# A change to a kernel

A Trainium2 kernel in raw Bass. Each change is traced through the code before it is run; then its result is given, and at the end why.

## The inputs

The reference program's inputs, by name, type and shape:

~~~text
L0_attn_x: float32 [2, 2048, 256]
L0_attn_ln1_w: float32 [256]
L0_attn_ln1_b: float32 [256]
L0_attn_q_w: float32 [64, 256]
L0_attn_q_b: float32 [64]
L0_attn_k_w: float32 [64, 256]
L0_attn_k_b: float32 [64]
L0_attn_v_w: float32 [256, 256]
L0_attn_v_b: float32 [256]
L0_attn_o_w: float32 [256, 256]
L0_attn_o_b: float32 [256]
L0_attn_ln2_w: float32 [256]
L0_attn_ln2_b: float32 [256]
L0_attn_f1_w: float32 [1024, 256]
L0_attn_f1_b: float32 [1024]
L0_attn_f2_w: float32 [256, 1024]
L0_attn_f2_b: float32 [256]
L0_ffn_gate_w: float32 [8, 256]
L0_ffn_w1: float32 [8, 1024, 256]
L0_ffn_b1: float32 [8, 1024]
L0_ffn_w2: float32 [8, 256, 1024]
L0_ffn_b2: float32 [8, 256]
L0_c: float32 [2, 256]
L0_wmod: float32 [256, 1536]
~~~

## The kernel

This version passes the check below. Parts that the changes do not touch are left out, as marked.

~~~python
from contextlib import ExitStack
import numpy as np
import concourse.bass as bass
from concourse import mybir
F32 = mybir.dt.float32
F32R = mybir.dt.float32r
BF16 = mybir.dt.bfloat16
I32 = mybir.dt.int32
U32 = mybir.dt.uint32
ALU = mybir.AluOpType
ACT = mybir.ActivationFunctionType
AX_X = mybir.AxisListType.X
P = 128
LN_EPS = 1e-5
ATTN_EPS = 1e-6
DVE_ROUND = 67
POOL_ROUND = 9
def adaln_moe_program(nc, x, c, wmod, wqk, qk_b, ln1_w, ln1_b, v_w, v_b, o_w, o_b, ln2_w, ln2_b,
                      f1, f1_b, f2, f2_b, gate, w1, b1, w2, b2, out):
    B, N, D = x.shape
    KD = D // P
    H = f1.shape[-1]
    MH = H // P
    E = w1.shape[0]
    T = B * N
    TT = 2
    NT = B * TT
    GB = TT * P
    GW = NT * P
    NG = N // GB
    NF = wqk.shape[-1] // 2
# ... lines 32 to 39 stand in the diff
        def sb(name, shape, dt=F32):
            return ctx.enter_context(nc.sbuf_tensor(name, shape, dt))
        at = {}
        def sb_marked(name, shape, dt=F32):
            t = sb(name, shape, dt)
            at[name] = nc.sbuf_base - int(np.prod(shape[1:])) * 4
            return t
        def sb_over(name, shape, under, off=0):
            return nc.alloc_sbuf_tensor_at(name, shape, F32, offset=at[under] + off)
# ... lines 49 to 54 left out
        up_hi = [sb(f"up_hi{s}", [P, KD, H], F32R) for s in (0, 1)]
        up_lo = [sb_marked(f"up_lo{s}", [P, KD, H], F32R) for s in (0, 1)]
# ... lines 57 to 68 left out
        gb_bc = sb("gb_bc", [P, 2, D])
# ... lines 70 to 74 left out
        b1_cur = sb("b1_cur", [P, MH])
        b2_cur = sb("b2_cur", [P, D])
        ones = sb("ones", [P, P])
        ident = sb("ident", [P, P])
# ... lines 79 to 82 left out
        slot_base = sb("slot_base", [P, E])
        neg_half = sb("neg_half", [P, NT])
        xa = sb("xa", [P, NT, D])
        hob = sb("hob", [P, NT, D])
        xn1 = sb("xn1", [P, NT, D])
        xt1_hi, xt1_lo = (sb(f"xt1_{s}", [P, KD, GW], F32R) for s in ("hi", "lo"))
        xt2_hi = sb_marked("xt2_hi", [P, KD, GW], F32R)
# ... lines 90 to 96 stand in the diff
        val = sb("val", [P, NT, DV])
        state = sb("state", [P, B, DV])
        h2 = sb("h2", [P, NT, D])
        xn2 = sb("xn2", [P, NT, D])
# ... lines 101 to 103 left out
        act_hi = sb_marked("act_hi", [P, MH, GW], F32R)
        act_lo = sb_marked("act_lo", [P, MH, GW], F32R)
        RING = 4
# ... lines 107 to 123 left out
        place = sb("place", [P, NT, E])
        place2 = sb("place2", [P, 2, NT, E])
        pos = sb("pos", [P, 2 * NT])
# ... lines 127 to 151 stand in the diff
        v_raw = x2[:, 0:2, :]
        o_raw = x2[:, 2:4, :]
        wqk_raw = res[:, 0, :].rearrange("p (k n) -> p k n", k=KD)
        wvo_raw = hob[:, 0:2, :]
        rep = sb_over("rep", [P, 8, P], "xt2_hi")
        cvec = sb("cvec", [P, KD, B])
        csig = sb("csig", [P, KD, B])
        TP = [bank("tp0"), bank("tp1")]
        AT = [bank("at0"), bank("at1"), bank("at2")]
        FF = [bank("ff0"), bank("ff1")]
        YP = bank("yp")
        mod_bank = [TP[0], TP[1], FF[0], FF[1], FF[0], FF[1]]
# ... lines 164 to 171 stand in the diff
                s[name] = sem(name)
            return s[name]
        for name in """ld_c ld_mod ld_mod_rest ld_vec ld_attn ld_ffn ld_first ld_rows consts mod_w mod_c silu_e silu_rep mod_mm mod_copied mod_ready
                prep_vec wvo_mm wvo_raw_ready wprep ffn_bias ffn_bias_mm bias_ready first_hi first_set pool_step dve_step
# ... lines 176 to 189 left out
        def alone(eng):
            eng.sem_inc(s["passed"], 1)
        def group_of(src, b, g):
            return src.rearrange("b (g t p) d -> b g p t d", t=TT, p=P)[b, g]
        def bc(ap, shape):
            return ap.broadcast_to(shape)
# ... lines 196 to 204 stand in the diff
            wmod_in = wmod.rearrange("(k p) n -> p k n", p=P)
            sp.dma_start(cvec[:], c).then_inc(s["ld_c"], 16)
# ... lines 207 to 248 left out
            store_x2(NG - 2)
            load_residual(NG - 1)
            store_x2(NG - 1)
            sp.wait_ge(s["h3_ready"], NG)
            sp.wait_ge(s["res_ready"], NG)
# ... lines 254 to 280 stand in the diff
            def product(dst, lhs, rhs, chunks):
                last = None
                for k in range(chunks):
                    lh, ll = lhs(k)
                    rh, rl = rhs(k)
                    pe.matmul(dst, lh, rh, start=(k == 0), stop=False)
# ... lines 287 to 293 stand in the diff
            def mod_products(n, b):
                for k in range(KD):
                    last = pe.matmul(mod_bank[2 * n + b][:], rep[:, B * k + b, :], wmod_raw[:, k, 512 * n:512 * n + 512],
                                     start=(k == 0), stop=(k == KD - 1))
                last.then_inc(s["mod_mm"], 1)
# ... lines 299 to 301 left out
            for k in range(KD):
                for n in range(KD):
                    last = pe.matmul(FF[1][:, D * k:D * k + D], v_raw[:, n, P * k:P * k + P], o_raw[:, n, :],
                                     start=(n == 0), stop=(n == KD - 1))
            last.then_inc(s["wvo_mm"], 1)
            pe.wait_ge(s["ld_vec"], 16 * 5)
            for k in range(KD):
                last = pe.matmul(YP[:, D:D + 1], wqk_raw[:, k, :], vec[:, LN1B.start + k:LN1B.start + k + 1],
# ... lines 310 to 314 left out
            for k in range(KD):
                last = pe.matmul(YP[:, 0:D], rep[:, 6 + k, :], o_raw[:, k, :], start=False, stop=(k == KD - 1))
            last.then_inc(s["wvo_mm"], 1)
# ... lines 318 to 321 left out
            def ffn_bias():
                pe.wait_ge(s["ld_ffn"], 16 * 6)
                for m in range(MH):
                    for k in range(KD):
                        last = pe.matmul(YP[:, F1B.start + m:F1B.start + m + 1], raw_up[:, k, P * m:P * m + P],
                                         vec[:, LN2B.start + k:LN2B.start + k + 1], start=(k == 0), stop=(k == KD - 1))
                last.then_inc(s["ffn_bias_mm"], 1)
            def transpose_group(src, banks, done):
                for k in range(KD):
                    for t in range(NT):
                        last = pe.transpose(banks[k][:, P * t:P * t + P], src[:, t, P * k:P * k + P], ident[:])
                    last.then_inc(s[done], 1)
# ... lines 334 to 345 left out
            def t3(g, A):
# ... lines 347 to 349 left out
                else:
                    pe.wait_ge(s["h2_ready"], NG)
                    pe.wait_ge(s["state_ready"], NG * B)
                transpose_group(h3, TP, "t3_done")
            def queries_keys(a):
                pe.wait_ge(s["t1_hi"], a * KD + KD)
                pe.wait_ge(s["t1_lo"], a * KD + KD)
                product(AT[0][:], lambda k: (wqk_hi[:, k, :], wqk_lo[:, k, :]),
                        lambda k: (xt1_hi[:, k, :], xt1_lo[:, k, :]), KD).then_inc(s["qk_done"], 1)
            def route(g):
                pe.wait_ge(s["t3_copied"], g * KD + KD)
                pe.wait_ge(s["x2_ready"], g * B + B)
                for t in range(NT):
                    for k in range(KD):
                        last = pe.matmul(YP[:, E * t:E * t + E], h3t[:, k, P * t:P * t + P], gate_sb[:, k, :],
                                         start=(k == 0), stop=(k == KD - 1))
                last.then_inc(s["gate_done"], 1)
            def values(a):
                for j in range(2):
                    for t in (2 * j, 2 * j + 1):
                        tok = slice(P * t, P * t + P)
                        last = product(AT[1 + j][:, D * (t % 2):D * (t % 2) + D],
# ... lines 372 to 374 left out
            def ffn_up(f, chunks, first=False):
                for m in chunks:
# ... lines 377 to 381 left out
                    hid = slice(P * m, P * m + P)
# ... lines 383 to 426 left out
            def carry(a, b):
                for t in range(TT):
                    last = pe.matmul(carry_bank[b][:, 0:DV], kt[:, TT * b + t, :], val[:, TT * b + t, :],
                                     start=(t == 0), stop=(t == TT - 1))
                last.then_inc(s["kv_done"], 1)
# ... lines 432 to 499 left out
            with pe.Fori(2, NG - 1) as i:
                iteration(i, True, True, True, True)
            iteration(NG - 1, True, True, True, False)
# ... lines 503 to 550 stand in the diff
            def step(ins):
# ... lines 552 to 558 stand in the diff
            def normed(kind, n, src, dst):
                act.wait_ge(s[SHIFTED[kind]], n + 1)
                for t in range(NT):
                    last = act.activation(dst[:, t, 0:D], src[:, t, 0:D], ACT.Identity, bias=shift[kind][:, t:t + 1],
                                          scale=rstd[kind][:, t:t + 1])
                    if t == TT - 1:
                        last.then_inc(s[NORMED[kind]], 1)
                last.then_inc(s[NORMED[kind]], 1)
# ... lines 567 to 584 left out
            def mod_copies(n):
                for b in range(B):
                    act.wait_ge(s["mod_mm"], 2 * n + b + 1)
                    act.activation(mod[:, b, 2 * n:2 * n + 2, :].rearrange("p j d -> p (j d)"), mod_bank[2 * n + b][:],
                                   ACT.Copy).then_inc(s["mod_copied"], 1)
# ... lines 590 to 593 left out
            def head(hi, banks, done, sem_out, base):
                for k in range(KD):
                    act.wait_ge(s[done], base + k + 1)
                    act.activation(hi[:, k, :], banks[k][:], ACT.Copy).then_inc(s[sem_out], 1)
            def gelu(f, chunks):
                for m in chunks:
                    act.wait_ge(s["ff1_done"], f * MH + m + 1)
                    act.wait_ge(s["act_split"], f * MH + max(0, m - RING + 1))
# ... lines 602 to 604 left out
            def iteration(i, A, F, G, NEXT, first=False):
# ... lines 606 to 610 left out
                if A:
                    act.wait_ge(s["elu_min"], i + 1)
                    act.activation(elu[:], elu[:], ACT.Exp).then_inc(s["elu_exp"], 1)
# ... lines 614 to 646 left out
                if A:
                    act.wait_ge(s["ff1_done"], i * MH)
# ... lines 649 to 656 left out
            iteration(NG - 1, True, True, True, False)
            iteration(NG, False, True, True, False)
            act.wait_ge(s["ld_first"], 32)
            act.activation(up_hi[0][:], first_up[:], ACT.Copy).then_inc(s["first_hi"], 1)
            act.activation(down_hi[0][:], first_down[:], ACT.Copy).then_inc(s["first_hi"], 1)
# ... lines 662 to 709 stand in the diff
            step(V.memset(kz[:], 0.0))
            step(V.memset(val[:, :, D:DV], 1.0))
            step(V.memset(neg_half[:], -0.5))
            step(V.memset(ones_bf[:], 1.0))
            step(V.memset(h3[:, :, META:ROW], 0.0))
# ... lines 715 to 729 left out
            for n, src in enumerate((LN1B, VB)):
                for k in range(KD):
                    V.tensor_scalar(rep[:, 4 + 2 * n + k, :], ones[:], vec[:, src.start + k:src.start + k + 1], None,
                                    ALU.mult).then_inc(s["prep_vec"], 1)
            def norm_stats(kind, n, src):
# ... lines 735 to 742 left out
                V.tensor_scalar(neg_mean[kind][:], mv[kind][:, :, 0], -1.0, None, ALU.mult).then_inc(s[VE[kind]], 1)
                V.tensor_scalar(ve[kind][:], mv[kind][:, :, 1], LN_EPS, None, ALU.add).then_inc(s[VE[kind]], 1)
# ... lines 745 to 758 left out
            def modulate(rows_, n, normed, one_plus, shift_row, done):
# ... lines 760 to 764 left out
                for b in range(B):
                    part = rows_[:, TT * b:TT * b + TT, 0:D]
                    last = V.tensor_tensor(part, part, mod[:, b, shift_row:shift_row + 1, :].broadcast_to([P, TT, D]),
                                           ALU.add)
                last.then_inc(s[done], 1)
            stats_x(0)
            for b in range(B):
                dve.wait_ge(s["mod_mm"], b + 1)
                step(V.tensor_copy(mod[:, b, SA, :], mod_bank[b][:, 0:D]))
                V.tensor_scalar(mod[:, b, CA, :], mod_bank[b][:, D:2 * D], 1.0, None, ALU.add).then_inc(s["mod_ready"], 1)
            def floor_gate(row, scratch, done):
# ... lines 776 to 782 left out
                V.scalar_tensor_tensor(g, g, 0.25, scratch, ALU.max, ALU.mult).then_inc(s[done], 1)
# ... lines 784 to 933 left out
            def iteration(i, A, F, G, NEXT, first=False):
# ... lines 935 to 953 left out
                if first:
                    dve.wait_ge(s["ffn_bias_mm"], 1)
                    V.tensor_tensor(f1b[:], f1b[:], YP[:, F1B], ALU.add).then_inc(s["bias_ready"], 1)
# ... lines 957 to 1011 left out
            with dve.Fori(2, NG - 1) as i:
                base[0] = (i - 2) * DVE_ROUND
                iteration(i, True, True, True, True)
            assert steps[0] - start == DVE_ROUND, steps[0] - start
            base[0] = (NG - 4) * DVE_ROUND
# ... lines 1017 to 1103 stand in the diff
            G_ = nc.gpsimd
            steps = [0]
            base = [0]
            def step(ins):
                steps[0] += 1
# ... lines 1109 to 1115 stand in the diff
            step(G_.memset(below[:], 1.0))
            step(G_.memset(pad_rows[:], 0.0))
            settle()
            step(G_.affine_select(out=ident[:], in_=ident[:], compare_op=ALU.not_equal, fill=1.0, base=0,
# ... lines 1120 to 1123 left out
            step(G_.affine_select(out=below[:], in_=below[:], compare_op=ALU.is_gt, fill=0.0, base=0,
                                  pattern=[[1, P]], channel_multiplier=-1))
            step(G_.iota(expert_id[:], pattern=[[1, E]], base=0, channel_multiplier=0,
                         allow_small_or_imprecise_dtypes=True))
            step(G_.iota(slot_base[:], pattern=[[CAP, E]], base=0, channel_multiplier=0,
# ... lines 1129 to 1135 stand in the diff
            G_.memset(e2[:], 0.0).then_inc(s["pads_ready"], 1)
            pool.drain().then_inc(s["consts"], 1)
            def power(kind, n):
# ... lines 1139 to 1144 left out
            def modulate(dst, one_plus, shift, done):
# ... lines 1146 to 1149 left out
                for b in range(B):
                    part = dst[:, TT * b:TT * b + TT, 0:D]
                    last = G_.tensor_tensor(part, part, mod[:, b, shift:shift + 1, :].broadcast_to([P, TT, D]), ALU.add)
                last.then_inc(s[done], 1)
# ... lines 1154 to 1169 left out
            def residual(a):
# ... lines 1171 to 1178 left out
                G_.tensor_tensor(res[:], res[:], h2[:], ALU.add).then_inc(s["res_ready"], 1)
            def load_up(e):
                G_.dma_start(raw_up[:], w1[e].rearrange("(k p) n -> p k n", p=P)).then_inc(s["up_loaded"], 16)
            def load_down(e):
                G_.dma_start(raw_down[:], w2[e].rearrange("(m p) n -> p m n", p=P)).then_inc(s["down_loaded"], 16)
            def iteration(i, A, F, G, NEXT, first=False):
# ... lines 1185 to 1199 left out
                if G and not F:
                    pool.wait_ge(s["gate_done"], NG)
# ... lines 1202 to 1204 left out
            pool.wait_ge(s["dve_step"], 7)
# ... lines 1206 to 1222 left out
            iteration(NG, False, True, True, False)
            pool.wait_ge(s["act_split"], NG * MH)
            load_down(1)
            iteration(NG + 1, False, False, True, False)
# ... lines 1227 to 1232 stand in the diff
                                      bass.IndirectOffsetOnAxis(ap=skip_u[:, 0:1], axis=0),
                                      pad_rows[:, t, 0:D], None, bounds_check=T - 1, oob_is_err=False,
                                      compute_op=ALU.add).then_inc(s["summed"], 16)
            pool.wait_ge(s["first_set"], 2)
            G_.memset(e2[:], 0.0).then_inc(s["down_ready"], 1)
# ... lines 1238 to 1247 stand in the diff
                        .then_inc(s["down_hi_ready"], 1)
                    pool.wait_ge(s["up_ready"], e + 2)
                    alone(pool)
# ... lines 1251 to 1254 left out
                    G_.tensor_tensor(down_lo[o][:], raw_down[:], down_hi[o][:].bitcast(F32), ALU.subtract) \
                        .then_inc(s["down_ready"], 1)
# ... lines 1257 to 1272 stand in the diff
def kernel(**inputs):
    import concourse.bacc as bacc
# ... lines 1275 to 1313 left out
~~~

## The check

Each version is built for the chip and then run in the instruction-level simulator with its race detector on. The run must end, and the outputs must be finite and agree with the reference within bounds. A version can fail by a data race, a semaphore race, a deadlock, NaN or inf, wrong values, a read of memory that it has not written, or a refusal by the build. The simulator fills memory that was never written with NaN and refuses most reads of bytes that still belong to an earlier tile.

## Change 1, to the kernel above

~~~diff
--- before.py
+++ after.py
@@ -32,8 +32,8 @@
     DV = D + 2
     META = D
     ROW = D + 8
-    TR = 2 * P
-    CAP = T + TR
+    TWO, THREE = 2, 3
+    CAP = T + THREE * P
     assert B == 2 and KD == 2 and MH == 8 and E == 8 and 2 * NF == P and NG >= 4
     slots = nc.dram_tensor("slots", (E * CAP, ROW), F32, kind="Internal").ap()
     with ExitStack() as ctx:
@@ -90,7 +90,7 @@
         xt2_lo = sb("xt2_lo", [P, KD, GW], F32R)
         h3t = raw_up[:, 0, :].rearrange("p (k n) -> p k n", k=KD)
         probs = raw_up[:, 1, 0:2 * 384].rearrange("p (b n) -> p b n", b=B)
-        elu = sb("elu", [P, GW])
+        elu = sb_marked("elu", [P, GW])
         qk = sb("qk", [P, GW])
         kz = sb("kz", [P, GW])
         kt = sb("kt", [P, NT, P])
@@ -127,25 +127,26 @@
         pos_u = sb("pos_u", [P, 2 * NT], U32)
         next_slot = sb("next_slot", [P, E])
         token = sb("token", [P, NT])
-        cnt_f = sb("cnt_f", [P, 3, E])
-        cnt_i = sb("cnt_i", [P, 3, E], I32)
-        table = sb("table", [P, 3, E], I32)
-        rows = hob[:, :, :].rearrange("p t d -> p (t d)")[:, 0:2 * ROW].rearrange("p (t r) -> p t r", t=2)
-        pad_rows = sb("pad_rows", [P, 2, ROW])
+        COUNT, PAIRS, ODD, UNITS, ALL, HALF = range(6)
+        cnt_f = sb("cnt_f", [P, 6, E])
+        cnt_i = sb("cnt_i", [P, 4, E], I32)
+        table = sb("table", [P, 4, E], I32)
+        rows = hob[:, :, :].rearrange("p t d -> p (t d)")[:, 0:THREE * ROW].rearrange("p (t r) -> p t r", t=THREE)
+        pad_rows = sb("pad_rows", [P, THREE, ROW])
         skip_u = sb("skip_u", [P, 1], U32)
-        meta = sb("meta", [P, 2, 8])
+        meta = sb("meta", [P, THREE, 8])
         cur_e = sb("cur_e", [P, 1])
-        is_e = sb("is_e", [P, 2, 2])
-        w_two = sb("w_two", [P, 2, 2])
-        w_row = sb("w_row", [P, 2])
-        tok_u = sb("tok_u", [P, 2], U32)
-        g_row = xn2[:, 0:2, :]
-        y = xn1[:, 0:2, :]
-        r_ring = h2[:, :, :].rearrange("p t d -> p (t d)").rearrange("p (r n) -> p r n", n=TR)
-        r_hi = act_hi[:, :, 0:TR]
-        r_lo = act_lo[:, :, 0:TR]
-        rt_hi = xt1_hi[:, :, 0:TR]
-        rt_lo = xt1_lo[:, :, 0:TR]
+        is_e = sb("is_e", [P, THREE, 2])
+        w_two = sb("w_two", [P, THREE, 2])
+        w_row = sb("w_row", [P, THREE])
+        tok_u = sb("tok_u", [P, THREE], U32)
+        g_row = xn2[:, 0:THREE, :]
+        y = xn1[:, 0:THREE, :]
+        r_ring = sb_over("r_ring", [P, RING, THREE * P], "elu")
+        r_hi = act_hi[:, :, 0:THREE * P]
+        r_lo = act_lo[:, :, 0:THREE * P]
+        rt_hi = xt1_hi[:, :, 0:THREE * P]
+        rt_lo = xt1_lo[:, :, 0:THREE * P]
         wmod_raw = sb_over("wmod_raw", [P, KD, 6 * D], "act_lo")
         first_up = sb_over("first_up", [P, KD, H], "up_lo0")
         first_down = sb_over("first_down", [P, MH, D], "down_lo0")
@@ -164,8 +165,8 @@
         F1B = slice(D + 8, D + 8 + MH)
         down_bank = [FF[0], FF[1], AT[0], YP]
         carry_bank = [TP[1], YP]
-        up_bank = [FF[0], FF[1], AT[0], AT[1]]
-        y_bank = [YP, AT[2]]
+        up_bank = {TWO: [FF[0], FF[1], AT[0], AT[1]], THREE: [FF[0], FF[1], AT[0]]}
+        y_bank = [YP, AT[2], AT[1]]
         s = {}
         def S(name):
             if name not in s:
@@ -196,9 +197,20 @@
         def flat(ap):
             return ap
         def pad(eng, e):
-            n = eng.value_load(table[0:1, 0, e:e + 1], min_val=0, max_val=T)
-            eng.dma_start(slots[bass.ds(n + e * CAP, TR), :].rearrange("(s p) r -> p s r", p=P),
+            n = eng.value_load(table[0:1, COUNT, e:e + 1], min_val=0, max_val=T)
+            eng.dma_start(slots[bass.ds(n + e * CAP, THREE * P), :].rearrange("(s p) r -> p s r", p=P),
                           pad_rows[:]).then_inc(s["padded"], 16)
+        def expert(eng, e):
+            pairs = eng.value_load(table[0:1, PAIRS, bass.ds(e, 1)], min_val=0, max_val=T // (TWO * P))
+            odd = eng.value_load(table[0:1, ODD, bass.ds(e, 1)], min_val=0, max_val=1)
+            units = eng.value_load(table[0:1, UNITS, bass.ds(e, 1)], min_val=2, max_val=2 + 2 * T // P + 3 * E)
+            return pairs, odd, units
+        def tiles_of(eng, pairs, odd, units, tile):
+            with eng.If(pairs > 0):
+                with eng.Fori(0, pairs) as i:
+                    tile(units + i * TWO, TWO, i)
+            with eng.If(odd > 0):
+                tile(units + pairs * TWO, THREE, pairs)
         block = ctx.enter_context(nc.Block())
         @block.sync
         def _(sp):
@@ -254,27 +266,29 @@
             for e in range(E):
                 sp.dma_start(b2_all[:, e // 4, e % 4, :], b2[e].partition_broadcast(P)).then_inc(s["b2_loaded"], 16)
             sp.wait_ge(s["table_ready"], 1)
-            sp.wait_ge(s["pads_ready"], 3)
+            sp.wait_ge(s["pads_ready"], 4)
             for e in range(E // 2):
                 pad(sp, e)
             sp.wait_ge(s["padded"], 16 * E)
             sp.wait_ge(s["scattered"], 16 * 2 * NT * NG)
             sp.wait_ge(s["x2_stored"], 16 * B * NG)
+            def load_rows(e, u, width, i):
+                sp.wait_ge(s["rt_done"], u)
+                alone(sp)
+                sp.wait_ge(s["meta_read"], u)
+                alone(sp)
+                for t in range(width):
+                    sp.dma_start(rows[:, t, :], slots[bass.ds(e * CAP + i * (TWO * P) + t * P, P), :]) \
+                        .then_inc(s["rows_loaded"], 16)
             with sp.Fori(0, E) as e:
-                tiles = sp.value_load(table[0:1, 1, bass.ds(e, 1)], min_val=1, max_val=T // TR)
-                first = sp.value_load(table[0:1, 2, bass.ds(e, 1)], min_val=1, max_val=2 * T // TR + E)
-                with sp.Fori(0, tiles) as i:
-                    sp.wait_ge(s["rt_done"], first + i)
-                    sp.wait_ge(s["meta_read"], first + i)
-                    sp.dma_start(rows, slots[bass.ds(e * CAP + i * TR, TR), :].rearrange("(s p) r -> p s r", p=P)) \
-                        .then_inc(s["rows_loaded"], 16)
-            tiles = sp.value_load(table[0:1, 1, E - 1:E], min_val=1, max_val=T // TR)
-            first = sp.value_load(table[0:1, 2, E - 1:E], min_val=1, max_val=2 * T // TR + E)
-            sp.wait_ge(s["rt_done"], first + tiles)
-            sp.wait_ge(s["meta_read"], first + tiles)
-            sp.dma_start(rows, slots[0:TR, :].rearrange("(s p) r -> p s r", p=P)).then_inc(s["rows_loaded"], 16)
-            sp.wait_ge(s["summed"], (first + tiles) * 32)
-            sp.wait_ge(s["rows_loaded"], (first + tiles) * 16 + 16)
+                pairs, odd, units = expert(sp, e)
+                tiles_of(sp, pairs, odd, units, lambda u, width, i: load_rows(e, u, width, i))
+            pairs, odd, units = expert(sp, E - 1)
+            end = units + pairs * TWO + odd * THREE
+            load_rows(0, end, TWO, 0)
+            sp.wait_ge(s["summed"], end * 16)
+            alone(sp)
+            sp.wait_ge(s["rows_loaded"], end * 16 + 32)
             alone(sp)
         @block.tensor
         def _(pe):
@@ -287,7 +301,7 @@
                     pe.matmul(dst, lh, rl, start=False, stop=False)
                     last = pe.matmul(dst, ll, rh, start=False, stop=(k == chunks - 1))
                 return last
-            for name, per_tile in (("rt_done", 1), ("l1_done", MH), ("l2_done", 2)):
+            for name, per_tile in (("rt_done", TWO), ("l1_done", TWO * MH), ("l2_done", TWO)):
                 pe.sem_inc(s[name], per_tile)
             pe.wait_ge(s["ld_mod"], 16)
             pe.wait_ge(s["silu_rep"], KD * B)
@@ -503,48 +517,60 @@
             iteration(NG, False, True, True, False)
             iteration(NG + 1, False, False, True, False)
             pe.drain().then_inc(s["phase1_over"], 1)
-            def rows_back(g):
-                pe.wait_ge(s["rows_loaded"], g * 16 + 16)
-                pe.wait_ge(s["rt_lo_done"], g)
+            def rows_back(u):
+                pe.wait_ge(s["rows_loaded"], u * 16 + TWO * 16)
+                pe.wait_ge(s["rt_lo_done"], u)
                 for k in range(KD):
-                    for t in range(2):
-                        last = pe.transpose(TP[0][:, TR * k + P * t:TR * k + P * t + P], rows[:, t, P * k:P * k + P], ident[:])
+                    for t in range(TWO):
+                        last = pe.transpose(TP[0][:, P * (TWO * k + t):P * (TWO * k + t) + P],
+                                            rows[:, t, P * k:P * k + P], ident[:])
+                last.then_inc(s["rt_done"], TWO)
+            def third_back(u):
+                pe.wait_ge(s["rows_loaded"], u * 16 + THREE * 16)
+                pe.wait_ge(s["rt_lo_done"], u)
+                for k in range(KD):
+                    last = pe.transpose(TP[1][:, P * k:P * k + P], rows[:, TWO, P * k:P * k + P], ident[:])
                 last.then_inc(s["rt_done"], 1)
-            def expert_up(g, w):
-                pe.wait_ge(s["rt_hi_done"], g + 1)
-                pe.wait_ge(s["rt_lo_done"], g + 1)
+            def expert_up(u, width, w):
+                pe.wait_ge(s["rt_hi_done"], u + width)
+                pe.wait_ge(s["rt_lo_done"], u + width)
+                banks = up_bank[width]
                 for m in range(MH):
-                    pe.wait_ge(s["relu_done"], g * MH + max(0, m - 3))
+                    pe.wait_ge(s["relu_done"], u * MH + width * max(0, m - len(banks) + 1))
+                    if m == len(up_bank[THREE]):
+                        pe.wait_ge(s["y_ready"], u)
                     hid = slice(P * m, P * m + P)
-                    product(up_bank[m % 4][:, 0:TR], lambda k: (up_hi[w][:, k, hid], up_lo[w][:, k, hid]),
-                            lambda k: (rt_hi[:, k, :], rt_lo[:, k, :]), KD).then_inc(s["l1_done"], 1)
-            def expert_down(g, w):
-                pe.wait_ge(s["y_ready"], g * 2)
-                for t in range(2):
+                    product(banks[m % len(banks)][:, 0:P * width], lambda k: (up_hi[w][:, k, hid], up_lo[w][:, k, hid]),
+                            lambda k: (rt_hi[:, k, 0:P * width], rt_lo[:, k, 0:P * width]), KD) \
+                        .then_inc(s["l1_done"], width)
+            def expert_down(u, width, w):
+                pe.wait_ge(s["y_ready"], u)
+                for t in range(width):
                     for m in range(MH):
                         if t == 0:
-                            pe.wait_ge(s["r_split"], g * MH + m + 1)
+                            pe.wait_ge(s["r_split"], u * MH + width * (m + 1))
                         dst = y_bank[t][:, 0:D]
                         row = slice(P * t, P * t + P)
                         pe.matmul(dst, r_hi[:, m, row], down_hi[w][:, m, :], start=(m == 0), stop=False)
                         pe.matmul(dst, r_hi[:, m, row], down_lo[w][:, m, :], start=False, stop=False)
                         last = pe.matmul(dst, r_lo[:, m, row], down_hi[w][:, m, :], start=False, stop=(m == MH - 1))
                     last.then_inc(s["l2_done"], 1)
+            def expert_tile(u, width, w):
+                if width == THREE:
+                    third_back(u)
+                expert_up(u, width, w)
+                rows_back(u + width)
+                expert_down(u, width, w)
             pe.wait_ge(s["table_ready"], 1)
             pe.wait_ge(s["phase1_over"], 5)
-            rows_back(1)
+            rows_back(TWO)
             with pe.Fori(0, E // 2) as pair:
                 for w in (0, 1):
-                    tiles = pe.value_load(table[0:1, 1, bass.ds(pair * 2 + w, 1)], min_val=1, max_val=T // TR)
-                    first = pe.value_load(table[0:1, 2, bass.ds(pair * 2 + w, 1)], min_val=1, max_val=2 * T // TR + E)
+                    pairs, odd, units = expert(pe, pair * 2 + w)
                     pe.wait_ge(s["up_ready"], pair * 2 + w + 1)
                     pe.wait_ge(s["down_ready"], pair * 2 + w + 1)
                     alone(pe)
-                    with pe.Fori(0, tiles) as i:
-                        g = first + i
-                        expert_up(g, w)
-                        rows_back(g + 1)
-                        last = expert_down(g, w)
+                    tiles_of(pe, pairs, odd, units, lambda u, width, i: expert_tile(u, width, w))
         @block.scalar
         def _(act):
             steps = [0]
@@ -552,7 +578,7 @@
                 steps[0] += 1
                 ins.then_inc(s["act_step"], 1)
                 act.wait_ge(s["act_step"], steps[0])
-            for name, per_tile in (("rt_hi_done", 1), ("relu_done", MH)):
+            for name, per_tile in (("rt_hi_done", TWO), ("relu_done", TWO * MH)):
                 act.sem_inc(s[name], per_tile)
             act.wait_ge(s["ld_c"], 16)
             act.activation(csig[:], cvec[:], ACT.Exp, scale=-1.0).then_inc(s["silu_e"], 1)
@@ -662,48 +688,54 @@
             iteration(NG + 1, False, False, True, False)
             act.drain().then_inc(s["phase1_over"], 1)
             act.wait_ge(s["table_ready"], 1)
-            act.wait_ge(s["pads_ready"], 3)
+            act.wait_ge(s["pads_ready"], 4)
             for e in range(E // 2, E):
                 pad(act, e)
             act.wait_ge(s["phase1_over"], 5)
-            def rows_head(g):
-                act.wait_ge(s["rt_done"], g + 1)
-                act.activation(rt_hi, TP[0][:].rearrange("p (k n) -> p k n", k=KD), ACT.Copy) \
-                    .then_inc(s["rt_hi_done"], 1)
-            rows_head(1)
+            def rows_head(u):
+                act.wait_ge(s["rt_done"], u + TWO)
+                act.activation(rt_hi[:, :, 0:TWO * P], TP[0][:].rearrange("p (k n) -> p k n", k=KD), ACT.Copy) \
+                    .then_inc(s["rt_hi_done"], TWO)
+            def expert_tile(u, width):
+                if width == THREE:
+                    act.wait_ge(s["rt_done"], u + THREE)
+                    act.activation(rt_hi[:, :, TWO * P:THREE * P], TP[1][:, 0:KD * P].rearrange("p (k n) -> p k n", k=KD),
+                                   ACT.Copy).then_inc(s["rt_hi_done"], 1)
+                act.wait_ge(s["l2_done"], u)
+                banks = up_bank[width]
+                for m in range(MH):
+                    src = banks[m % len(banks)][:, 0:P * width]
+                    act.wait_ge(s["l1_done"], u * MH + width * (m + 1))
+                    act.wait_ge(s["r_split"], u * MH + width * max(0, m - RING + 1))
+                    act.activation(r_ring[:, m % RING, 0:P * width], src, ACT.Relu, bias=b1_cur[:, m:m + 1])
+                    act.activation(r_hi[:, m, 0:P * width], src, ACT.Relu, bias=b1_cur[:, m:m + 1]) \
+                        .then_inc(s["relu_done"], width)
+                rows_head(u + width)
+            rows_head(TWO)
             with act.Fori(0, E // 2) as pair:
                 for w in (0, 1):
                     e = pair * 2 + w
-                    tiles = act.value_load(table[0:1, 1, bass.ds(e, 1)], min_val=1, max_val=T // TR)
-                    first = act.value_load(table[0:1, 2, bass.ds(e, 1)], min_val=1, max_val=2 * T // TR + E)
+                    pairs, odd, units = expert(act, e)
                     act.wait_ge(s["up_loaded"], e * 16 + 16)
                     act.activation(up_hi[1 - w][:], raw_up[:], ACT.Copy).then_inc(s["up_hi_ready"], 1)
-                    act.wait_ge(s["relu_done"], first * MH)
+                    act.wait_ge(s["relu_done"], units * MH)
                     act.activation(b1_cur[:], b1_all[:, bass.ds(e, 1), :].rearrange("p e m -> p (e m)"), ACT.Copy) \
                         .then_inc(s["act_step"], 1)
                     act.wait_ge(s["act_step"], e + 1)
-                    with act.Fori(0, tiles) as i:
-                        g = first + i
-                        act.wait_ge(s["l2_done"], g * 2)
-                        for m in range(MH):
-                            act.wait_ge(s["l1_done"], g * MH + m + 1)
-                            act.wait_ge(s["r_split"], g * MH + max(0, m - RING + 1))
-                            act.activation(r_ring[:, m % RING, :], up_bank[m % 4][:, 0:TR], ACT.Relu,
-                                           bias=b1_cur[:, m:m + 1])
-                            act.activation(r_hi[:, m, :], up_bank[m % 4][:, 0:TR], ACT.Relu, bias=b1_cur[:, m:m + 1]) \
-                                .then_inc(s["relu_done"], 1)
-                        rows_head(g + 1)
+                    alone(act)
+                    tiles_of(act, pairs, odd, units, lambda u, width, i: expert_tile(u, width))
         @block.vector
         def _(dve):
             steps = [0]
             base = [0]
-            def step(ins):
-                steps[0] += 1
-                ins.then_inc(s["dve_step"], 1)
+            def step(ins, n=1):
+                steps[0] += n
+                ins.then_inc(s["dve_step"], n)
             def settle():
                 dve.wait_ge(s["dve_step"], base[0] + steps[0])
             V = nc.vector
-            for name, per_tile in (("meta_read", 1), ("r_split", MH), ("rt_lo_done", 1), ("y_ready", 2), ("up_ready", 1)):
+            for name, per_tile in (("meta_read", TWO), ("r_split", TWO * MH), ("rt_lo_done", TWO), ("y_ready", TWO),
+                                   ("up_ready", 1)):
                 dve.sem_inc(s[name], per_tile)
             V.memset(ones[:], 1.0).then_inc(s["mod_c"], 1)
             step(V.memset(state[:], 0.0))
@@ -1017,87 +1049,104 @@
             iteration(NG - 1, True, True, True, False)
             iteration(NG, False, True, True, False)
             iteration(NG + 1, False, False, True, False)
-            step(V.tensor_tensor(cnt_f[:, 0, :], next_slot[:], slot_base[:], ALU.subtract))
-            settle()
-            step(V.tensor_scalar(cnt_f[:, 1, :], cnt_f[:, 0, :], float(TR - 1), None, ALU.add))
-            settle()
-            step(V.tensor_copy(cnt_i[:, 0:2, :], cnt_f[:, 0:2, :]))
-            settle()
-            step(V.tensor_single_scalar(cnt_i[:, 2, :], cnt_i[:, 1, :], TR.bit_length() - 1, ALU.logical_shift_right))
-            settle()
-            step(V.tensor_copy(cnt_f[:, 1, :], cnt_i[:, 2, :]))
-            settle()
-            step(V.tensor_scalar(cnt_f[:, 1, :], cnt_f[:, 1, :], 1.0, None, ALU.max))
-            step(V.memset(cnt_f[:, 2, 0:1], 1.0))
-            settle()
+            step(V.tensor_tensor(cnt_f[:, COUNT, :], next_slot[:], slot_base[:], ALU.subtract))
+            settle()
+            step(V.tensor_scalar(cnt_f[:, ALL, :], cnt_f[:, COUNT, :], float(P - 1), None, ALU.add))
+            settle()
+            step(V.tensor_copy(cnt_i[:, 0, :], cnt_f[:, ALL, :]))
+            settle()
+            step(V.tensor_single_scalar(cnt_i[:, 1, :], cnt_i[:, 0, :], P.bit_length() - 1, ALU.logical_shift_right))
+            settle()
+            step(V.tensor_copy(cnt_f[:, ALL, :], cnt_i[:, 1, :]))
+            settle()
+            step(V.tensor_scalar(cnt_f[:, ALL, :], cnt_f[:, ALL, :], float(TWO), None, ALU.max))
+            settle()
+            step(V.tensor_copy(cnt_i[:, 2, :], cnt_f[:, ALL, :]))
+            settle()
+            step(V.tensor_single_scalar(cnt_i[:, 3, :], cnt_i[:, 2, :], 1, ALU.logical_shift_right))
+            settle()
+            step(V.tensor_copy(cnt_f[:, HALF, :], cnt_i[:, 3, :]))
+            step(V.memset(cnt_f[:, UNITS, 0:1], float(TWO)))
+            settle()
+            step(V.tensor_scalar(cnt_f[:, PAIRS, :], cnt_f[:, HALF, :], -2.0, None, ALU.mult))
+            settle()
+            step(V.tensor_tensor(cnt_f[:, ODD, :], cnt_f[:, ALL, :], cnt_f[:, PAIRS, :], ALU.add))
+            settle()
+            step(V.tensor_tensor(cnt_f[:, PAIRS, :], cnt_f[:, HALF, :], cnt_f[:, ODD, :], ALU.subtract))
             for e in range(1, E):
-                step(V.tensor_tensor(cnt_f[:, 2, e:e + 1], cnt_f[:, 2, e - 1:e], cnt_f[:, 1, e - 1:e], ALU.add))
-                settle()
-            V.tensor_copy(table[:], cnt_f[:]).then_inc(s["table_ready"], 1)
+                step(V.tensor_tensor(cnt_f[:, UNITS, e:e + 1], cnt_f[:, UNITS, e - 1:e], cnt_f[:, ALL, e - 1:e], ALU.add))
+                settle()
+            V.tensor_copy(table[:], cnt_f[:, 0:4, :]).then_inc(s["table_ready"], 1)
             step(V.memset(cur_e[:], -1.0))
             settle()
             dve.drain().then_inc(s["phase1_over"], 1)
             dve.wait_ge(s["table_ready"], 1)
             dve.wait_ge(s["phase1_over"], 5)
             dve.wait_ge(s["b2_loaded"], 16 * E)
-            def rows_rest(g):
-                dve.wait_ge(s["rt_hi_done"], g + 1)
-                V.tensor_tensor(rt_lo, TP[0][:].rearrange("p (k n) -> p k n", k=KD), rt_hi.bitcast(F32),
-                                ALU.subtract).then_inc(s["rt_lo_done"], 1)
-            def take_meta(g):
-                dve.wait_ge(s["rows_loaded"], g * 16 + 16)
-                V.tensor_copy(meta[:], rows[:, :, META:ROW]).then_inc(s["meta_read"], 1)
-            take_meta(1)
-            rows_rest(1)
+            def rows_rest(u):
+                dve.wait_ge(s["rt_hi_done"], u + TWO)
+                V.tensor_tensor(rt_lo[:, :, 0:TWO * P], TP[0][:].rearrange("p (k n) -> p k n", k=KD),
+                                rt_hi[:, :, 0:TWO * P].bitcast(F32), ALU.subtract).then_inc(s["rt_lo_done"], TWO)
+            def take_meta(u):
+                dve.wait_ge(s["rows_loaded"], u * 16 + TWO * 16)
+                V.tensor_copy(meta[:, 0:TWO, :], rows[:, 0:TWO, META:ROW]).then_inc(s["meta_read"], TWO)
+            def expert_tile(e, u, width):
+                base[0] = (NG - 4) * DVE_ROUND + e * HEAD + (u - TWO) * UNIT
+                before = steps[0]
+                if width == THREE:
+                    dve.wait_ge(s["rt_hi_done"], u + THREE)
+                    V.tensor_tensor(rt_lo[:, :, TWO * P:THREE * P], TP[1][:, 0:KD * P].rearrange("p (k n) -> p k n", k=KD),
+                                    rt_hi[:, :, TWO * P:THREE * P].bitcast(F32), ALU.subtract) \
+                        .then_inc(s["rt_lo_done"], 1)
+                    dve.wait_ge(s["rows_loaded"], u * 16 + THREE * 16)
+                    V.tensor_copy(meta[:, TWO, :], rows[:, TWO, META:ROW]).then_inc(s["meta_read"], 1)
+                for m in range(MH):
+                    dve.wait_ge(s["relu_done"], u * MH + width * (m + 1))
+                    V.tensor_tensor(r_lo[:, m, 0:P * width], r_ring[:, m % RING, 0:P * width],
+                                    r_hi[:, m, 0:P * width].bitcast(F32), ALU.subtract).then_inc(s["r_split"], width)
+                dve.wait_ge(s["summed"], u * 16)
+                dve.wait_ge(s["meta_read"], u + width)
+                step(V.tensor_scalar(is_e[:, 0:width], meta[:, 0:width, 0:2], cur_e[:, 0:1], None, ALU.is_equal), width - 1)
+                settle()
+                step(V.tensor_tensor(w_two[:, 0:width], is_e[:, 0:width], meta[:, 0:width, 2:4], ALU.mult), width - 1)
+                settle()
+                step(V.tensor_reduce(w_row[:, 0:width], w_two[:, 0:width], AX_X, ALU.add))
+                step(V.tensor_copy(tok_u[:, 0:width], meta[:, 0:width, 4]))
+                for t in range(width):
+                    step(V.scalar_tensor_tensor(g_row[:, t, :], gb_bc[:, 1, :], meta[:, t, 5:6],
+                                                gb_bc[:, 0, :], ALU.mult, ALU.add))
+                rows_rest(u + width)
+                settle()
+                take_meta(u + width)
+                for t in range(width):
+                    dve.wait_ge(s["l2_done"], u + t + 1)
+                    step(V.tensor_tensor(y[:, t, :], y_bank[t][:, 0:D], b2_cur[:], ALU.add))
+                    settle()
+                    V.scalar_tensor_tensor(y[:, t, :], y[:, t, :], w_row[:, t:t + 1], g_row[:, t, :],
+                                           ALU.mult, ALU.mult).then_inc(s["y_ready"], 1)
+                assert steps[0] - before == width * UNIT, steps[0] - before
+                steps[0] = before
+            take_meta(TWO)
+            rows_rest(TWO)
             done_before = steps[0]
-            HEAD, TILE = 2, 8
+            HEAD, UNIT = 2, 4
             with dve.Fori(0, E // 2) as pair:
                 for w in (0, 1):
                     e = pair * 2 + w
-                    tiles = dve.value_load(table[0:1, 1, bass.ds(e, 1)], min_val=1, max_val=T // TR)
-                    first = dve.value_load(table[0:1, 2, bass.ds(e, 1)], min_val=1, max_val=2 * T // TR + E)
+                    pairs, odd, units = expert(dve, e)
                     dve.wait_ge(s["up_hi_ready"], e + 1)
                     V.tensor_tensor(up_lo[1 - w][:], raw_up[:], up_hi[1 - w][:].bitcast(F32), ALU.subtract) \
                         .then_inc(s["up_ready"], 1)
-                    base[0] = (NG - 4) * DVE_ROUND + e * HEAD + (first - 1) * TILE
+                    base[0] = (NG - 4) * DVE_ROUND + e * HEAD + (units - TWO) * UNIT
                     before = steps[0]
-                    dve.wait_ge(s["y_ready"], first * 2)
+                    dve.wait_ge(s["y_ready"], units)
                     step(V.tensor_copy(b2_cur[:], mod[:, bass.ds(e // 4, 1), bass.ds(e % 4, 1), :]
                                        .rearrange("p b j d -> p (b j d)")))
                     step(V.tensor_scalar(cur_e[:], cur_e[:], 1.0, None, ALU.add))
                     settle()
                     alone(dve)
                     assert steps[0] - before == HEAD
-                    with dve.Fori(0, tiles) as i:
-                        g = first + i
-                        base[0] = (NG - 4) * DVE_ROUND + e * HEAD + (g - 1) * TILE
-                        before = steps[0]
-                        for m in range(MH):
-                            dve.wait_ge(s["relu_done"], g * MH + m + 1)
-                            V.tensor_tensor(r_lo[:, m, :], r_ring[:, m % RING, :], r_hi[:, m, :].bitcast(F32),
-                                            ALU.subtract).then_inc(s["r_split"], 1)
-                        dve.wait_ge(s["summed"], g * 32)
-                        dve.wait_ge(s["meta_read"], g + 1)
-                        step(V.tensor_scalar(is_e[:], meta[:, :, 0:2], cur_e[:, 0:1], None, ALU.is_equal))
-                        settle()
-                        step(V.tensor_tensor(w_two[:], is_e[:], meta[:, :, 2:4], ALU.mult))
-                        settle()
-                        step(V.tensor_reduce(w_row[:], w_two[:], AX_X, ALU.add))
-                        step(V.tensor_copy(tok_u[:], meta[:, :, 4]))
-                        for t in range(2):
-                            step(V.scalar_tensor_tensor(g_row[:, t, :], gb_bc[:, 1, :], meta[:, t, 5:6],
-                                                        gb_bc[:, 0, :], ALU.mult, ALU.add))
-                        rows_rest(g + 1)
-                        settle()
-                        take_meta(g + 1)
-                        for t in range(2):
-                            dve.wait_ge(s["l2_done"], g * 2 + t + 1)
-                            step(V.tensor_tensor(y[:, t, :], y_bank[t][:, 0:D], b2_cur[:], ALU.add))
-                            settle()
-                            V.scalar_tensor_tensor(y[:, t, :], y[:, t, :], w_row[:, t:t + 1], g_row[:, t, :],
-                                                   ALU.mult, ALU.mult).then_inc(s["y_ready"], 1)
-                        assert steps[0] - before == TILE, steps[0] - before
-                        steps[0] = before
+                    tiles_of(dve, pairs, odd, units, lambda u, width, i: expert_tile(e, u, width))
                     steps[0] = done_before
         @block.gpsimd
         def _(pool):
@@ -1109,7 +1158,7 @@
                 ins.then_inc(s["pool_step"], 1)
             def settle():
                 pool.wait_ge(s["pool_step"], base[0] + steps[0])
-            pool.sem_inc(s["rows_loaded"], 16)
+            pool.sem_inc(s["rows_loaded"], TWO * 16)
             for t in (ident,):
                 step(G_.memset(t[:], 0.0))
             step(G_.memset(causal[:], 1.0))
@@ -1129,7 +1178,7 @@
                          allow_small_or_imprecise_dtypes=True))
             step(G_.iota(token[:].rearrange("p (b t) -> p b t", b=B), pattern=[[N, B], [P, TT]], base=0,
                          channel_multiplier=1, allow_small_or_imprecise_dtypes=True))
-            for t in range(2):
+            for t in range(THREE):
                 G_.memset(pad_rows[:, t, META + 4:META + 5], float(T)).then_inc(s["pads_ready"], 1)
             step(G_.iota(skip_u[:], pattern=[[0, 1]], base=T, channel_multiplier=0))
             settle()
@@ -1227,6 +1276,14 @@
             pool.drain().then_inc(s["phase1_over"], 2)
             pool.wait_ge(s["phase1_over"], 5)
             pool.wait_ge(s["table_ready"], 1)
+            def sum_rows(u, width):
+                for t in range(width):
+                    pool.wait_ge(s["y_ready"], u + t + 1)
+                    alone(pool)
+                    G_.indirect_dma_start(out.rearrange("b n d -> (b n) d"),
+                                          bass.IndirectOffsetOnAxis(ap=tok_u[:, t:t + 1], axis=0),
+                                          y[:, t, :], None, bounds_check=T - 1, oob_is_err=False,
+                                          compute_op=ALU.add).then_inc(s["summed"], 16)
             pool.wait_ge(s["x2_stored"], 16 * B * NG)
             for t in range(2):
                 G_.indirect_dma_start(out.rearrange("b n d -> (b n) d"),
@@ -1238,10 +1295,9 @@
             with pool.Fori(0, E // 2) as pair:
                 for w in (0, 1):
                     e = pair * 2 + w
-                    tiles = pool.value_load(table[0:1, 1, bass.ds(e, 1)], min_val=1, max_val=T // TR)
-                    first = pool.value_load(table[0:1, 2, bass.ds(e, 1)], min_val=1, max_val=2 * T // TR + E)
+                    pairs, odd, units = expert(pool, e)
                     pool.wait_ge(s["down_loaded"], e * 16 + 16)
-                    pool.wait_ge(s["l2_done"], first * 2)
+                    pool.wait_ge(s["l2_done"], units)
                     alone(pool)
                     o = 1 - w
                     G_.tensor_copy(down_hi[o][:, 0:MH // 2, :], raw_down[:, 0:MH // 2, :]) \
@@ -1257,16 +1313,9 @@
                     pool.wait_ge(s["down_ready"], e + 2)
                     alone(pool)
                     load_down((e + 2) % E)
-                    pool.wait_ge(s["summed"], first * 32)
+                    pool.wait_ge(s["summed"], units * 16)
                     alone(pool)
-                    with pool.Fori(0, tiles) as i:
-                        for t in range(2):
-                            pool.wait_ge(s["y_ready"], (first + i) * 2 + t + 1)
-                            alone(pool)
-                            G_.indirect_dma_start(out.rearrange("b n d -> (b n) d"),
-                                                  bass.IndirectOffsetOnAxis(ap=tok_u[:, t:t + 1], axis=0),
-                                                  y[:, t, :], None, bounds_check=T - 1, oob_is_err=False,
-                                                  compute_op=ALU.add).then_inc(s["summed"], 16)
+                    tiles_of(pool, pairs, odd, units, lambda u, width, i: sum_rows(u, width))
             pool.wait_ge(s["up_loaded"], 16 * (E + 1))
             pool.wait_ge(s["down_loaded"], 16 * (E + 1))
 OUT_SHAPE = (2, 2048, 256)
~~~

### Trace

1. Hunks in order.
 - CAP becomes T + 384 and names TWO and THREE appear. `elu` is marked.
 - cnt_f has 6 rows, cnt_i and table 4. `rows` is 3*ROW wide over hob, pad_rows, meta, is_e, w_two, w_row and tok_u get three slots, and r_ring moves over elu. r_hi, r_lo, rt_hi and rt_lo are 384 wide.
 - up_bank depends on width; y_bank gains AT[1].
 - `pad` writes 384 rows; `expert` and `tiles_of` are new.
 - SP: pads_ready 4, and one DMA per 128 rows on rows_loaded.
 - PE: seeds in units, `third_back` through TP[1], width-dependent waits.
 - ACT, DVE, Pool: the same unit counting, new table arithmetic, `sum_rows`, three pad memsets.

2. Table arithmetic. T = 4096. ALL = max(ceil(n/128), 2), HALF = ALL >> 1, ODD = ALL - 2*HALF, PAIRS = HALF - ODD. ALL = 2 gives 1, 0; ALL = 3 gives 0, 1; ALL = 9 gives HALF 4, ODD 1, PAIRS 3, which is 3*2 + 3 = 9. ALL = 32 gives 16 pairs, the declared maximum. Each dependent step has a `settle()`; PAIRS is covered by the settle inside the UNITS loop. Rows 0 to 3 are COUNT, PAIRS, ODD, UNITS, exactly what `cnt_f[:, 0:4, :]` copies.

3. Do overlays fit? r_ring needs 4*384*4 = 6144 bytes; elu, qk and kz are 2048 each and adjacent, so 6144. ACT first writes r_ring after `act.wait_ge(s["phase1_over"], 5)`, to which PE, ACT and DVE give 1 each and Pool 2. rows needs 792 of hob's 1024 floats. The 384 columns of rt and r views fit GW = 512.

4. Pads. For n = 4096 the pad covers up to e*CAP + 4480, exactly CAP. At n = 0 an expert reads 256 rows, inside the 384 padded. pads_ready receives three memsets plus e2, so 4, the value both waiters use.

5. DVE step count per tile: 2(w-1) + 1 + 1 + w + w = 4w. For 2 that is 8, for 3 it is 12, matching UNIT = 4. base uses (u - 2)*4 plus e*HEAD, and steps[0] is restored after each traced tile. This agrees.

6. PSUM. A width-3 up product takes 1536 bytes, inside one 2 KiB bank. AT[1] is both up_bank[TWO][3] and y_bank[2]. When a pair follows a triple, PE reaches m = 3 and meets `if m == len(up_bank[THREE]): pe.wait_ge(s["y_ready"], u)`, so DVE has finished reading all three results. In the other direction, a triple's expert_down waits r_split at its own tile's counts, after ACT has finished all of the older pair's reads. FF[0] at m = 3 of a triple waits relu_done of u*8 + 3, that is chunk 0 read by ACT. TP[1]: ACT copies, DVE subtracts after rt_hi_done u + 3, and the next third_back waits rt_lo_done. Ordered.

7. Can the unit waits stick? First trip u = 2: PE rows_back(2) needs rows_loaded 64; Pool's seed is 32 and two DMAs add 32. rt_done goes 2 to 4. For a triple at u = 2, third_back needs 32 + 48 = 80, then rt_done is 5, and SP's next load waits 5. meta_read goes 2, 4, 5. summed starts at 32 from the two skip DMAs and waits are u*16. At the end SP loads two more slices and waits end*16 + 32. No cycle appears.

8. Which increments meet the rows_loaded waits? SP runs, for a triple,
 `for t in range(width): sp.dma_start(rows[:, t, :], ...).then_inc(s["rows_loaded"], 16)`
with no wait between the three. PE's rows_back(u) waits `u * 16 + TWO * 16` and then transposes only slices 0 and 1. DVE's take_meta(u) waits for the same number and reads slices 0 and 1.
 For a pair, exactly 32 increments can be outstanding past u*16, because the next load waits rt_done and meta_read at u + 2. The threshold then means both transfers landed.
 For a triple, 48 increments are outstanding. With u = 2 the value runs from 32 to 80 and the threshold is 64. Slices 0 and 2 alone can supply it, or partial counts from all three, while slice 1 is still being written.

9. Does queue order close that? All three issue from SP. The Trainium skill's page "DMA: Bandwidth & Descriptors" says completion is not FIFO per issuing engine and that in-flight DMAs sharing one semaphore can fill each other's count, with stale partitions observed. `alone(sp)` comes before the loop and only increments `passed`; it orders nothing between slices. SP's gates, rt_done >= u and meta_read >= u, cover the load as a whole, so slice 2 is issued without knowing that slices 0 and 1 landed. Nothing closes it.

10. Does a triple occur? Two choices for each of 4096 tokens give 8192 entries over eight experts, about 1024 each, so ALL is near 8 or 9. Unless every expert has an even count, the ODD branch runs. The inputs are not printed, but an odd count somewhere is very likely. The triple is last in its expert, so its slices are prefetched while the preceding tile is worked on, with PE sitting at the intermediate threshold.

11. Remaining places. Waits of u*16 + 48 are full counts. `summed` waits are full multiples of whole tiles. tok_u and y are rewritten only after summed reaches u*16, and y_ready rises by one per slice on one in-order engine. rt_hi is rewritten after l1_done of the whole tile. These hold. The SBUF total cannot be formed; growth is small.

12. Weighing: arithmetic, banks and overlays hold up. The fault met first is the intermediate wait on rows_loaded, which increments of slice 2 can help to meet in place of slices 0 or 1. The same hole also leaves a data race on rows, but the semaphore is its direct form. The forecast is a semaphore race report at a width-3 tile. A remaining doubt is whether transfers of one queue are treated as finishing in order, and whether the data produces an odd count.

Verdict before the run: it fails with a semaphore race (chance of passing: 20 in 100).

### Result

The version failed with a semaphore race.

~~~text
SemaphoreRace: PE (I-1773) waits for semaphore $176 rows_loaded >= 192, which can be met by SP (I-344) (incremented it to 176), SP (I-351) (incremented it to 192) and also by SP (I-351) (incremented it to 192), SP (I-358) (incremented it to 208): on hardware the wait may pass after either.
~~~

## Trying a fix

Step 8. PE I-1773 waits rows_loaded >= 192, which is u = 10: SP I-344 and I-351, slices 0 and 1, make 176 and 192, and I-358, slice 2, makes 208. Slice 2 must be issued only after their 32 increments; that also covers take_meta on DVE.

~~~diff
--- before.py
+++ after.py
@@ -279,4 +279,7 @@
                 alone(sp)
                 for t in range(width):
+                    if t == TWO:
+                        sp.wait_ge(s["rows_loaded"], u * 16 + TWO * 16)
+                        alone(sp)
                     sp.dma_start(rows[:, t, :], slots[bass.ds(e * CAP + i * (TWO * P) + t * P, P), :]) \
                         .then_inc(s["rows_loaded"], 16)
~~~

With u * 16 + 32 waited on SP, slice 2 follows every increment that rows_back and take_meta count, so it cannot stand in for slice 0 or 1. No total changes, and the new wait needs only two transfers already issued, so it closes no cycle. The added wait uses registers as the others do. The main risk is a second fault in the triple's path that the race hid. Chance of passing: 80 in 100.

The patched version passed the check.

The pass confirms that holding back slice 2 closes the race; the patched version was not run on a chip. The patch cures the fault and gives up the overlap of slice 2 with slices 0 and 1. "Slice 2 must be issued only after their 32 increments" is too strong: a semaphore of its own for slice 2, waited on in `third_back` and before the copy of `meta[:, TWO, :]`, would also separate the counts, provided that the thresholds on `rows_loaded`, which count three slices for each triple, were counted anew. That was not tried.

## Why change 1 failed

The deciding rule is in the Trainium skill's "DMA: Bandwidth & Descriptors": completion is not FIFO per issuing engine, and DMAs in flight on one semaphore can fill each other's count.

On a chip, by that page, PE or DVE could read stale rows; this was not run. The kernel before the change loaded both slices in one DMA and waited for its full 16.

The trace in hindsight. Step 8 decided it, with step 9 ruling out queue order. Step 10 rested on a guess about the routing counts. The result settles both open doubts of step 12: an odd tile is reached, since the gates on `rt_done` and `meta_read` keep a third transfer from being outstanding after a pair, and for this wait the checker does not credit one queue's issue order as completion order. The data race on `rows` mentioned in step 12 comes from the same hole, and the added wait closes it in the patched version.

To carry over. When one load is split into several DMAs on one semaphore, check for each wait whether more increments can be outstanding than its threshold counts. A prefix threshold on a shared semaphore is safe if the later DMA's increments are ordered after the wait itself, or after the increments that the wait counts; it races when they are ordered after neither.
